# A change to a kernel

A Trainium2 kernel in raw Bass. Each change is traced through the code before it is run; then its result is given, and at the end why.

## The inputs

From the reference program:

~~~python
kernel_name = 'mk_conv_preact_d2_conv_nchw512_r2_f55387'
~~~

The reference program's inputs, by name, type and shape:

~~~text
x: float32 [16, 256, 32, 32]
L0_conv_conv_w: float32 [64, 256, 1, 1]
L0_conv_conv_b: float32 [64]
L0_conv_conv_k_w: float32 [1, 2, 1, 1]
L0_conv_conv_k_b: float32 [1]
L0_conv_conv_k2_w: float32 [1, 2, 1, 1]
L0_conv_conv_k2_b: float32 [1]
L0_conv_conv_kernel_w: float32 [25, 1, 1, 1]
L0_conv_conv_kernel_b: float32 [25]
L0_conv_conv_kernel2_w: float32 [9, 1, 1, 1]
L0_conv_conv_kernel2_b: float32 [9]
L0_conv_adap_bias: float32 [64]
L0_conv_atrous_bias: float32 [64]
L0_conv_fuse_w: float32 [256, 128, 1, 1]
L0_conv_fuse_b: float32 [256]
L1_conv_Wq: float32 [256, 256]
L1_conv_Wkv: float32 [512, 256]
L1_conv_Wout_w: float32 [256, 256]
L1_conv_Wout_b: float32 [256]
L1_conv_rel_h: float32 [31, 16]
L1_conv_rel_w: float32 [31, 16]
~~~

## The kernel

This version passes the check below.

~~~python
from contextlib import ExitStack
import numpy as np
import concourse.bass as bass
from concourse import mybir
F32 = mybir.dt.float32
BF16 = mybir.dt.bfloat16
ALU = mybir.AluOpType
ACT = mybir.ActivationFunctionType
AX = mybir.AxisListType
N, C, H, W = 16, 256, 32, 32
HW = H * W
HALF = HW // 2
NC2 = C // 128
CM = 64
GROUP = 8
EPS = 1e-5
BATCH = 4
BATCHES = N // BATCH
PAIRS = N // 2
PITCH = W + 2
PLANE = (H // 2 + 1) * PITCH
RING = 12
CG, NG = 8, 8
DX = 5
SLOTS = 2 * DX
KP = SLOTS * CG
PASSES = 3
KINDS = 4
TERMS = PASSES * KINDS
SPAN = (H // 2 + 2) * PITCH
RUN = SPAN - 2
GSET = 4 * SPAN
GRING, WRING = 3, 3
QUAD = 32
WSET = PASSES * 4 * QUAD
VALS = 2 * 4 * TERMS
WIN = 16
KEYS = WIN * WIN
IN0, IN1 = 8, 24
CHAINS = ((0, 1, 2, 3), (4, 5, 6, 7), (8, 9, 10, 11), (12, 13), (14,), (15,))
CHAIN_OF = {n: b for b, images in enumerate(CHAINS) for n in images}
EARLY = 3
LATE_AT = 3
BY_VECTOR = ((N - 2, 1), (N - 1, 1))
STATS = [4 * (n + 1) for n in range(N - 2)] + [4 * N - 6, 4 * N - 4]
CONST = 128 + 8 + 8
LOADC = 256 + 80 + 8
def build(nc, x, first, loads, fusion, tables, wkv, wout_t, out):
    with ExitStack() as ctx:
        def sb(name, shape, dt=F32):
            return ctx.enter_context(nc.sbuf_tensor(name, shape, dt))
        def pb(name, size):
            return ctx.enter_context(nc.psum_tensor(name, [128, size], F32))
        def sem(name):
            return ctx.enter_context(nc.semaphore(name))
        xs = sb("xs", [128, N * NC2 * HW])
        fc = sb("fc", [128, 2 + RING * PLANE + PITCH + 2])
        gs = sb("gs", [128, GRING * GSET])
        wd = sb("wd", [128, WRING * WSET])
        y = sb("y", [128, HW])
        cst = sb("cst", [128, CONST])
        used = [2 * GSET]
        def early(*shape):
            size = int(np.prod(shape))
            used[0] += size
            ap = gs[:, used[0] - size:used[0]]
            names = "abcde"[:len(shape)]
            return ap.rearrange(f"p ({' '.join(names)}) -> p {' '.join(names)}", **dict(zip(names, shape)))
        wv, wot, ldc, tm, gx = early(512), early(512), early(LOADC), early(5 * 2 * TERMS), early(NG * N)
        bst, sq = early(BATCH, NC2, 2, 6), early(BATCHES * 4)
        gmean, gneg, gvar, rstd, cenx = (early(BATCHES, BATCH, NC2) for _ in range(5))
        gm, gmr = early(NC2, N), early(BATCHES, NC2, BATCH)
        gmat, eye, sel, gmask = cst[:, 0:128], cst[0:KP, 128:136], ldc[0:CM, 256:336], ldc[0:CM, 336:344]
        cw = ldc[:, 0:256].rearrange("p (c m) -> p c m", c=NC2)
        cb, yb, fb, wb, own, other = (cst[:, a:b] for a, b in (
            (136, 137), (137, 138), (138, 140), (140, 142), (142, 143), (143, 144)))
        fw = sb("fw", [128, 2 * C])
        wk, bk, mix_a, mix_c, mix_d = (tm[0:KP, 2 * TERMS * i:2 * TERMS * (i + 1)] for i in range(5))
        awq = sb("awq", [128, 2 * TERMS])
        cwq = sb("cwq", [128, 2 * TERMS])
        dtq = sb("dtq", [128, 2 * TERMS])
        dall = sb("dall", [128, VALS])
        vals = sb("vals", [128, 2 * VALS])
        gr = sb("gr", [128, NG * N])
        gsum = sb("gsum", [128, NG])
        nwb1 = sb("nwb1", [128, NC2])
        nwb2 = sb("nwb2", [128, NC2])
        wbk = sb("wbk", [128, NC2])
        mv = sb("mv", [128, N, NC2, 2])
        fbias = sb("fbias", [128, N])
        acc = sb("acc", [128, N, NC2, 2])
        blk = sb("blk", [128, N * NC2, 3, 3])
        minus_half = sb("minus_half", [128, NC2 * BATCH])
        b6 = sb("b6", [128, 2, 2, 6])
        mvl = sb("mvl", [128, 2, 2])
        at = sb("at", [128, NC2 * C])
        chain = [sb(f"chain{b}", [128, 216]) for b in range(2)]
        def part(b, o, size):
            return chain[b % 2][:, o:o + size]
        cmean, cneg, cvar, crstd, cshift = ([part(b, 8 * i, 8) for b in range(2)] for i in range(5))
        wrow, wsum, cen, gnw, vec = ([part(b, o, n) for b in range(2)]
                                     for o, n in ((40, 48), (88, 32), (120, 32), (152, 32), (184, 32)))
        wlate = sb("wlate", [128, NC2 * BATCH * CM])
        wsc = [t.rearrange("p (c j m) -> p c j m", c=NC2, j=BATCH)
               for t in (y[:, 0:512], y[:, 512:1024], y[:, 0:512], wlate[:, :])]
        junkl = [wd[:, 512 * b:512 * (b + 1)].bitcast(BF16) for b in range(2)]
        junk = sb("junk", [128, HW], BF16)
        py = [pb(f"py{b}", HW) for b in range(2)]
        pf = pb("pf", NC2 * HW)
        s_const = sem("first_constants_loaded")
        s_fw = sem("fusion_weights_loaded")
        s_tm = sem("tap_tables_loaded")
        s_x = [sem(f"x_loaded{n}") for n in range(N + 1)]
        s_attw = sem("attention_weights_loaded")
        s_gs = [sem(f"shifted_copies_loaded{b}") for b in range(GRING)]
        s_dve = sem("dve_step")
        s_pool = sem("pool_step")
        s_half = sem("minus_half_ready")
        s_bias = sem("statistic_biases_ready")
        s_zero = sem("pads_zeroed")
        s_gin = sem("channel_stats_ready")
        s_xs = sem("x_sums_ready")
        s_gout = sem("group_stats_done")
        s_var = sem("variance_ready")
        s_rstd = sem("rstd_ready")
        s_gmr = sem("shift_ready")
        s_wsc = sem("scaled_weights_ready")
        s_pbias = sem("shift_product_done")
        s_fbias = sem("f_bias_ready")
        s_fmm = sem("f_products_done")
        s_fev = sem("f_stored")
        s_gm = sem("pixel_means_ready")
        s_ybias = sem("fusion_bias_product_done")
        s_fb = sem("fusion_bias_ready")
        s_gmm = sem("g_product_done")
        s_gx = sem("g_spread")
        s_rep = sem("g_copied_to_slots")
        s_gall = sem("g_and_d_ready")
        s_wd0 = sem("first_weights_ready")
        s_wd = sem("weights_ready")
        s_taps = sem("taps_done")
        s_ya = sem("first_half_stored")
        s_y = sem("y_ready")
        s_fuse = sem("fusion_done")
        s_res = sem("x1_part_ready")
        s_stat = sem("x1_statistic_done")
        s_statd = sem("x1_statistic_done_by_vector")
        s_blk = sem("block_sums_ready")
        s_atm = sem("attention_product_done")
        s_at = sem("attention_matrix_ready")
        s_grp = sem("x1_group_sums_done")
        s_cvar = sem("x1_variance_ready")
        s_gnw = sem("window_means_ready")
        s_att = sem("inner_vectors_done")
        s_vec = sem("inner_vectors_stored")
        s_inner = sem("inner_blocks_added")
        s_innerd = sem("inner_blocks_added_by_vector")
        s_store = sem("stored")
        def x1(n, c):
            return xs[:, (n * NC2 + c) * HW:(n * NC2 + c + 1) * HW]
        def image(ap):
            return ap.rearrange("p (r c) -> p r c", c=W)
        def channel_values(t):
            return t.rearrange("p (s j q o) -> p s j q o", s=2, j=PASSES, q=4)
        def table(t, s):
            return t[0:KP, TERMS * s:TERMS * (s + 1)].rearrange("p (j o) -> p j o", j=PASSES).unsqueeze(2).to_broadcast(
                [KP, PASSES, 4, KINDS])
        def per_group(ap):
            return ap.unsqueeze(1).unsqueeze(3).to_broadcast([KP, PASSES, 4, KINDS])
        def g_of(n, s):
            return per_group(gr[0:KP, 4 * N * s + n:4 * N * (s + 1):N])
        def diagonals(h, j0, j1):
            return wd[0:KP, h % WRING * WSET + 128 * j0:h % WRING * WSET + 128 * j1].rearrange("p (t m) -> p t m", m=CG)
        def spread(v, h, j0, j1):
            o = 4 * TERMS * (h % 2)
            return v[:, o + 16 * j0:o + 16 * j1].unsqueeze(2).to_broadcast([KP, 16 * (j1 - j0), CG])
        def eyes(j0, j1):
            return eye.unsqueeze(1).to_broadcast([KP, 16 * (j1 - j0), CG])
        def by_parity(ap):
            return ap.rearrange("p (a t w) -> p t a w", t=2, w=W)
        GSUMS, SHIFT, GPIX, GREP, YBIAS = 0, HALF, 3 * HALF, 3 * HALF + 32, 3 * HALF + 160
        def small(b):
            if b >= EARLY:
                return py[(b - EARLY) % 2][:, 0:HALF]
            return py[CHAINS[b][-1] % 2][:, 0:HALF]
        def products(b):
            if b >= EARLY:
                return py[(b - EARLY) % 2][:, HALF:HW]
            return py[(CHAINS[b][-1] + 1) % 2][:, 0:HALF]
        def quad(r):
            return slice(QUAD * r, QUAD * (r + 1))
        LO, HI = slice(0, 64), slice(64, 128)
        x_v = x.rearrange("n (c p) h w -> p (n c) (h w)", p=128)
        out_v = out.rearrange("n (c p) h w -> p (n c) (h w)", p=128)
        def add_inner(engine, n):
            b = CHAIN_OF[n]
            size = len(CHAINS[b])
            v = vec[b % 2][:, 0:8 * size].rearrange("p (c j w) -> p c j w", c=NC2, j=size)
            j = n - CHAINS[b][0]
            for c in range(NC2):
                img = image(x1(n, c))
                for k in range(2):
                    rows = img[:, IN0 + 8 * k:IN0 + 8 * k + 8, IN0:IN1].rearrange("p r (b c) -> p r b c", b=2)
                    vecs = v[:, c, j, 2 * k:2 * k + 2].unsqueeze(1).unsqueeze(3)
                    ins = engine.tensor_tensor(rows, rows, vecs.to_broadcast([128, 8, 2, 8]), ALU.add)
            return ins
        block = ctx.enter_context(nc.Block())
        @block.sync
        def _(sp):
            sp.dma_start(wv.rearrange("p (k c) -> p k c", k=2),
                         wkv[C:2 * C, :].rearrange("(k p) c -> p k c", p=128)).then_inc(s_attw, 16)
            sp.dma_start(wot.rearrange("p (k o) -> p k o", k=2),
                         wout_t.rearrange("(k p) o -> p k o", p=128)).then_inc(s_attw, 16)
            for n in range(N - 1):
                sp.dma_start(xs[:, n * NC2 * HW:(n + 1) * NC2 * HW].rearrange("p (c f) -> p c f", c=NC2),
                             x_v[:, n * NC2:(n + 1) * NC2, :]).then_inc(s_x[n], 16)
            for c in range(NC2):
                sp.dma_start(x1(N - 1, c), x_v[:, (N - 1) * NC2 + c, :]).then_inc(s_x[N - 1 + c], 16)
            sp.wait_ge(s_zero, 3)
            def copies(h):
                n, part_ = h // 2, h % 2
                sp.wait_ge(s_fev, n + 1)
                if h == 2:
                    sp.wait_ge(s_rep, 1)
                    sp.wait_ge(s_wsc, BATCHES)
                if h >= GRING:
                    sp.wait_ge(s_taps, h - GRING + 1)
                for q in range(4):
                    rows = fc[4 * part_ + q:128:NG, n % RING * PLANE:n % RING * PLANE + RUN]
                    step = rows.ap[0][0]
                    src = bass.AP(rows.tensor, rows.offset, [[step, 2 * CG], [1, DX], [1, RUN]])
                    o = h % GRING * GSET + q * SPAN
                    sp.dma_start(gs[0:KP, o:o + RUN], src).then_inc(s_gs[h % GRING], 16)
            def store_rows(n, r0, r1):
                src = xs[:, n * NC2 * HW:(n + 1) * NC2 * HW].rearrange("p (c f) -> p c f", c=NC2)
                sp.dma_start(out_v[:, n * NC2:(n + 1) * NC2, r0 * W:r1 * W],
                             src[:, :, r0 * W:r1 * W]).then_inc(s_store, 16)
            def outer(n):
                sp.wait_ge(s_res, 4 * n + 4)
                store_rows(n, 0, IN0)
                store_rows(n, IN1, H)
            def inner(n):
                if n < N - 2:
                    sp.wait_ge(s_inner, n + 1)
                else:
                    sp.wait_ge(s_innerd, n - (N - 3))
                store_rows(n, IN0, IN1)
            copies(0)
            copies(1)
            sp.dma_start(fw[:, :], fusion).then_inc(s_fw, 16)
            for n in range(1, N):
                copies(2 * n)
                copies(2 * n + 1)
                if n >= 3:
                    outer(n - 3)
                for b, images in enumerate(CHAINS):
                    if n - images[-1] in (5, 6):
                        for m in images[2 * (n - images[-1] - 5):][:2]:
                            inner(m)
            for n in range(N - 3, N):
                outer(n)
            for m in range(CHAINS[2][0], N):
                inner(m)
            sp.wait_ge(s_store, 16 * 3 * N)
        @block.gpsimd
        def _(pool):
            steps = [0]
            def link(ins):
                steps[0] += 1
                ins.then_inc(s_pool, 1)
                pool.wait_ge(s_pool, steps[0])
            pool.memset(minus_half[:, :], -0.5).then_inc(s_half, 1)
            pool.memset(fc[:, 0:2 + RING * PLANE].rearrange("p (r c) -> p r c", c=2)[:, 0::PITCH // 2, :],
                        0.0).then_inc(s_zero, 1)
            pool.memset(fc[:, 2:2 + RING * PLANE].rearrange("p (i f) -> p i f", i=RING)[:, :, 0:W], 0.0).then_inc(s_zero, 1)
            pool.memset(fc[:, 2 + RING * PLANE:], 0.0).then_inc(s_zero, 1)
            pool.wait_ge(s_half, 1)
            pool.wait_ge(s_const, 32)
            for k in range(BATCHES):
                pool.wait_ge(s_var, k + 1)
                pool.tensor_tensor(rstd[:, k].rearrange("p j c -> p (j c)"), gvar[:, k].rearrange("p j c -> p (j c)"),
                                   minus_half[:, :], ALU.pow).then_inc(s_rstd, 1)
                pool.wait_ge(s_rstd, k + 1)
                pool.tensor_tensor(gmr[:, k].rearrange("p c j -> p j c"), gmean[:, k], rstd[:, k],
                                   ALU.mult).then_inc(s_gmr, 1)
                if k == 2:
                    pool.wait_ge(s_fmm, BATCH)
                pool.tensor_tensor(wsc[k], cw[:, :, 0:CM].unsqueeze(2).to_broadcast([128, NC2, BATCH, CM]),
                                   rstd[:, k].rearrange("p j c -> p c j").unsqueeze(3).to_broadcast(
                                       [128, NC2, BATCH, CM]), ALU.mult).then_inc(s_wsc, 1)
            pool.wait_ge(s_gall, 1)
            def weights(n):
                if n == 2:
                    pool.wait_ge(s_wd0, 3)
                v = vals[0:KP, VALS * (n % 2):VALS * (n % 2 + 1)]
                for s in range(2):
                    ins = pool.tensor_tensor(channel_values(v)[:, s], table(awq, s), g_of(n, s), ALU.mult)
                link(ins)
                link(pool.tensor_tensor(v, v, dall[0:KP, :], ALU.add))
                link(pool.tensor_scalar(v, v, 0.0, None, ALU.max))
                for h in (2 * n, 2 * n + 1):
                    if h >= WRING:
                        pool.wait_ge(s_taps, h - WRING + 1)
                    pool.tensor_tensor(diagonals(h, 0, PASSES), spread(v, h, 0, PASSES), eyes(0, PASSES),
                                       ALU.mult).then_inc(s_wd, 1)
            def window_means(b):
                images = CHAINS[b]
                size = len(images)
                jc = NC2 * size
                blocks = blk[:, NC2 * images[0]:NC2 * (images[-1] + 1)]
                rows = wrow[b % 2][:, 0:6 * jc].rearrange("p (m a b) -> p m a b", a=2, b=3)
                sums = wsum[b % 2][:, 0:4 * jc].rearrange("p (m a b) -> p m a b", a=2, b=2)
                shift = cshift[b % 2][:, 0:jc]
                cens = cen[b % 2][:, 0:4 * jc]
                pool.wait_ge(s_cvar, b + 1)
                pool.tensor_tensor(crstd[b % 2][:, 0:jc], cvar[b % 2][:, 0:jc], minus_half[:, 0:jc], ALU.pow)
                pool.tensor_tensor(shift.rearrange("p (j c) -> p j c", c=NC2),
                                   cmean[b % 2][:, 0:jc].rearrange("p (j c) -> p j c", c=NC2),
                                   wbk[:, :].unsqueeze(1).to_broadcast([128, size, NC2]), ALU.add)
                pool.wait_ge(s_blk, images[-1] + 1)
                link(pool.tensor_tensor(rows, blocks[:, :, 0:2, :], blocks[:, :, 1:3, :], ALU.add))
                link(pool.tensor_tensor(sums, rows[:, :, :, 0:2], rows[:, :, :, 1:3], ALU.add))
                link(pool.tensor_tensor(cens.rearrange("p (m w) -> p m w", w=4),
                                        wsum[b % 2][:, 0:4 * jc].rearrange("p (m w) -> p m w", w=4),
                                        shift.unsqueeze(2).to_broadcast([128, jc, 4]), ALU.subtract))
                pool.tensor_tensor(gnw[b % 2][:, 0:4 * jc].rearrange("p (c j w) -> p j c w", c=NC2, j=size),
                                   cens.rearrange("p (j c w) -> p j c w", c=NC2, j=size),
                                   crstd[b % 2][:, 0:jc].rearrange("p (j c) -> p j c", c=NC2).unsqueeze(3).to_broadcast(
                                       [128, size, NC2, 4]), ALU.mult).then_inc(s_gnw, 1)
            def inner(n):
                pool.wait_ge(s_vec, CHAIN_OF[n] + 1)
                add_inner(pool, n).then_inc(s_inner, 1)
            weights(1)
            for p in range(1, N):
                if p + 1 < N:
                    weights(p + 1)
                for b, images in enumerate(CHAINS[:EARLY]):
                    if images[-1] + 3 == p:
                        window_means(b)
                    if p - images[-1] in (4, 5):
                        for n in images[2 * (p - images[-1] - 4):][:2]:
                            inner(n)
            inner(CHAINS[EARLY][0] - 2)
            window_means(EARLY)
            inner(CHAINS[EARLY][0] - 1)
            for n in CHAINS[EARLY]:
                inner(n)
            window_means(EARLY + 1)
            window_means(EARLY + 2)
        @block.scalar
        def _(act):
            act.dma_start(cst[:, :], first).then_inc(s_const, 16)
            act.dma_start(ldc, loads).then_inc(s_const, 16)
            act.dma_start(tm[0:KP], tables).then_inc(s_tm, 16)
            sums = [0]
            def x_sum(n, c):
                act.wait_ge(s_x[n + c] if n == N - 1 else s_x[n], 16)
                for e, (func, scale) in enumerate(((ACT.Copy, 1.0 / HW), (ACT.Square, HW ** -0.5))):
                    m = sums[0]
                    sums[0] += 1
                    if m >= 2:
                        act.wait_ge(s_xs, m - 1)
                    act.activation(junkl[m % 2], x1(n, c), func, scale=scale,
                                   accum_out=mv[:, n, c, e:e + 1]).then_inc(s_xs, 1)
            def f_bias(k):
                act.wait_ge(s_pbias, k + 1)
                act.activation(fbias[:, BATCH * k:BATCH * (k + 1)], pf[:, SHIFT + BATCH * k:SHIFT + BATCH * (k + 1)],
                               ACT.Identity, scale=-1.0, bias=cb).then_inc(s_fbias, 1)
            def store_f(k, j):
                n = BATCH * k + j
                src = (pf[:, 0:HW] if k == BATCHES - 1 else py[j // 2][:, :])[:, j % 2 * HALF:(j % 2 + 1) * HALF]
                act.wait_ge(s_fmm, n + 1)
                act.wait_ge(s_fbias, k + 1)
                o = 2 + n % RING * PLANE + PITCH
                dst = fc[:, o:o + PLANE - PITCH].rearrange("p (r c) -> p r c", c=PITCH)[:, :, 0:W]
                act.activation(dst, image(src), ACT.Relu, bias=fbias[:, n:n + 1]).then_inc(s_fev, 1)
            act.wait_ge(s_const, 32)
            act.wait_ge(s_zero, 3)
            for k in range(BATCHES):
                if k == 1:
                    act.wait_ge(s_atm, 1)
                    act.activation(at[:, :], pf[:, HW:HW + NC2 * C], ACT.Copy).then_inc(s_at, 1)
                x_sum(BATCH * k + 1, 0)
                x_sum(BATCH * k + 1, 1)
                if k == BATCHES - 1:
                    x_sum(N - 1, 0)
                if k:
                    f_bias(k - 1)
                    for j in range(BATCH):
                        store_f(k - 1, j)
                if k < BATCHES - 1:
                    x_sum(BATCH * k + 3, 0)
            f_bias(BATCHES - 1)
            def store_first(n):
                act.wait_ge(s_taps, 2 * n + 1)
                if n:
                    act.wait_ge(s_fuse, 4 * n)
                for t, mine in enumerate((own, other)):
                    act.activation(y[:, t * HALF:(t + 1) * HALF], py[n % 2][:, 0:HALF], ACT.Copy,
                                   scale=mine).then_inc(s_ya, 1)
            def late_f(first_):
                for h in range(2 * first_, 2 * first_ + 4):
                    act.wait_ge(s_gs[h % GRING], 64 * (h // GRING + 1))
                for j in range(first_, first_ + 2):
                    store_f(BATCHES - 1, j)
            stats = [0]
            def statistics(n, c):
                act.wait_ge(s_res, 4 * n + 2 * c + 2)
                for e, (func, scale, bias) in enumerate(((ACT.Identity, KEYS / HW, nwb1),
                                                         (ACT.Square, KEYS * HW ** -0.5, nwb2))):
                    m = stats[0]
                    stats[0] += 1
                    if m:
                        act.wait_ge(s_stat, m)
                    act.activation(junk[:, :], x1(n, c), func, scale=scale, bias=bias[:, c:c + 1],
                                   accum_out=acc[:, n, c, e:e + 1]).then_inc(s_stat, 1)
            act.wait_ge(s_bias, 1)
            for n in range(N):
                if n == LATE_AT + 1:
                    late_f(2)
                store_first(n)
                if n == 0:
                    late_f(0)
                if n >= 1:
                    for c in range(NC2):
                        if (n - 1, c) not in BY_VECTOR:
                            statistics(n - 1, c)
            statistics(N - 1, 0)
        @block.vector
        def _(dve):
            steps = [0]
            def link(ins):
                steps[0] += 1
                ins.then_inc(s_dve, 1)
                dve.wait_ge(s_dve, steps[0])
            def x_stats(n, cs):
                for c in cs:
                    dve.wait_ge(s_x[n + c] if n == N - 1 else s_x[n], 16)
                    for h in range(2):
                        ins = dve.bn_stats(bst[:, n % BATCH, c, h, :], x1(n, c)[:, h * HALF:(h + 1) * HALF])
                link(ins)
                for c in cs:
                    ins = dve.bn_aggr(mv[:, n, c, :], bst[:, n % BATCH, c, :, :].rearrange("p h s -> p (h s)"))
                link(ins)
            def squares(k):
                m = mv[:, BATCH * k:BATCH * k + 3:2, :, :]
                s = sq[:, 4 * k:4 * k + 4].rearrange("p (j c) -> p j c", c=NC2)
                link(dve.tensor_tensor(s, m[:, :, :, 0], m[:, :, :, 0], ALU.mult))
                dve.tensor_tensor(m[:, :, :, 1], m[:, :, :, 1], s, ALU.add)
            def last_square(k):
                m = mv[:, BATCH * k + 3, 1, :]
                dve.scalar_tensor_tensor(out=m[:, 1:2], in0=m[:, 0:1], scalar=m[:, 0:1], in1=m[:, 1:2],
                                         op0=ALU.mult, op1=ALU.add).then_inc(s_gin, 1)
            def variance(k):
                dve.wait_ge(s_gout, k + 1)
                out2 = pf[:, GSUMS + 16 * k:GSUMS + 16 * (k + 1)].rearrange("p (j c s) -> p j c s", j=BATCH, c=NC2)
                link(dve.tensor_copy(gmean[:, k], out2[:, :, :, 0]))
                link(dve.scalar_tensor_tensor(out=gneg[:, k], in0=gmean[:, k], scalar=-1.0, in1=gmean[:, k],
                                              op0=ALU.mult, op1=ALU.mult))
                dve.scalar_tensor_tensor(out=gvar[:, k], in0=out2[:, :, :, 1], scalar=EPS, in1=gneg[:, k],
                                         op0=ALU.add, op1=ALU.add).then_inc(s_var, 1)
                link(dve.tensor_tensor(cenx[:, k], mv[:, BATCH * k:BATCH * (k + 1), :, 0], gmean[:, k], ALU.subtract))
            def pixel_means(k):
                dve.wait_ge(s_rstd, k + 1)
                dve.tensor_tensor(gm[:, :, BATCH * k:BATCH * (k + 1)].rearrange("p c j -> p j c"), cenx[:, k],
                                  rstd[:, k], ALU.mult).then_inc(s_gm, 1)
            def constants():
                dve.wait_ge(s_tm, 16)
                dve.wait_ge(s_const, 32)
                dve.tensor_scalar(nwb1[:, :], wb, -1.0 * KEYS / HW, None, ALU.mult)
                dve.tensor_scalar(nwb2[:, :], wb, -1.0 * KEYS * HW ** -0.5, None, ALU.mult)
                dve.tensor_scalar(wbk[:, :], wb, float(KEYS), None, ALU.mult).then_inc(s_bias, 1)
                dt = dtq[0:KP, :]
                dve.tensor_tensor(awq[0:KP, :], wk, mix_a, ALU.mult)
                dve.scalar_tensor_tensor(out=cwq[0:KP, :], in0=wk, scalar=1.0 / N, in1=mix_c, op0=ALU.mult, op1=ALU.mult)
                link(dve.tensor_tensor(dt, mix_a, mix_c, ALU.add))
                link(dve.tensor_tensor(dt, dt, bk, ALU.mult))
                dve.tensor_tensor(dt, dt, mix_d, ALU.add)
                link(dve.tensor_tensor(fb, fb, wb, ALU.add))
            for k in range(BATCHES):
                x_stats(BATCH * k, (0, 1))
                if k:
                    variance(k - 1)
                x_stats(BATCH * k + 2, (0, 1))
                if k:
                    pixel_means(k - 1)
                squares(k)
                x_stats(BATCH * k + 3, (1,))
                last_square(k)
                if k == 0:
                    constants()
            variance(BATCHES - 1)
            pixel_means(BATCHES - 1)
            dve.wait_ge(s_gmm, 1)
            dve.scalar_tensor_tensor(out=gx[0:CM].rearrange("p (g n) -> p g n", g=NG),
                                     in0=pf[0:CM, GPIX:GPIX + N].unsqueeze(1).to_broadcast([CM, NG, N]),
                                     scalar=cb[0:CM, :], in1=gmask.unsqueeze(2).to_broadcast([CM, NG, N]),
                                     op0=ALU.add, op1=ALU.mult).then_inc(s_gx, 1)
            dve.wait_ge(s_rep, 1)
            link(dve.tensor_scalar(gr[0:KP, :], pf[0:KP, GREP:GREP + NG * N], 0.0, None, ALU.max))
            v0 = vals[0:KP, 0:VALS]
            da = dall[0:KP, :]
            vs, ds = channel_values(v0), channel_values(da)
            dve.tensor_tensor(vs[:, 0], table(awq, 0), g_of(0, 0), ALU.mult)
            link(dve.reduce_sum(gsum[0:KP, :], gr[0:KP, :].rearrange("p (g n) -> p g n", g=NG), AX.X))
            dve.tensor_tensor(vs[:, 1], table(awq, 1), g_of(0, 1), ALU.mult)
            for s in range(2):
                ins = dve.tensor_tensor(ds[:, s], table(cwq, s), per_group(gsum[0:KP, 4 * s:4 * s + 4]), ALU.mult)
            link(ins)
            for s in range(2):
                ins = dve.tensor_tensor(ds[:, s], ds[:, s], table(dtq, s), ALU.add)
            ins.then_inc(s_gall, 1)
            dve.wait_ge(s_gall, 1)
            link(dve.tensor_tensor(v0, v0, da, ALU.add))
            for h, j0, j1 in ((0, 0, 1), (0, 1, PASSES), (1, 0, PASSES)):
                dve.scalar_tensor_tensor(out=diagonals(h, j0, j1), in0=spread(v0, h, j0, j1), scalar=0.0,
                                         in1=eyes(j0, j1), op0=ALU.max, op1=ALU.mult).then_inc(s_wd0, 1)
            def residual(n):
                for c in range(NC2):
                    rows = by_parity(x1(n, c))
                    for t in range(2):
                        bank = 2 * c + t
                        dve.wait_ge(s_fuse, 4 * n + bank + 1)
                        dve.scalar_tensor_tensor(out=rows[:, t], in0=image(pf[:, bank * HALF:(bank + 1) * HALF]),
                                                 scalar=fb[:, c:c + 1], in1=rows[:, t], op0=ALU.add,
                                                 op1=ALU.add).then_inc(s_res, 1)
            def merge(n):
                dve.wait_ge(s_taps, 2 * n + 2)
                for t, mine in enumerate((other, own)):
                    half = y[:, t * HALF:(t + 1) * HALF]
                    dve.wait_ge(s_ya, 2 * n + t + 1)
                    dve.scalar_tensor_tensor(out=half, in0=py[n % 2][:, HALF:HW], scalar=mine, in1=half,
                                             op0=ALU.mult, op1=ALU.add).then_inc(s_y, 1)
            def block_sums(n, cs=(0, 1)):
                dve.wait_ge(s_res, 4 * n + 4)
                for c in cs:
                    v = image(x1(n, c))[:, 4:28, 4:28]
                    for a in range(3):
                        ins = dve.reduce_sum(blk[:, n * NC2 + c, a, :],
                                             v[:, 8 * a:8 * a + 8, :].rearrange("p r (b c) -> p b r c", b=3), AX.XY)
                if 1 in cs:
                    ins.then_inc(s_blk, 1)
            def statistics(n, c):
                k = BY_VECTOR.index((n, c))
                dve.wait_ge(s_res, 4 * n + 2 * c + 2)
                for h in range(2):
                    ins = dve.bn_stats(b6[:, k, h, :], x1(n, c)[:, h * HALF:(h + 1) * HALF])
                link(ins)
                link(dve.bn_aggr(mvl[:, k, :], b6[:, k, :, :].rearrange("p h s -> p (h s)")))
                a = acc[:, n, c, :]
                link(dve.tensor_scalar(a[:, 0:1], mvl[:, k, 0:1], float(KEYS), wbk[:, c:c + 1], ALU.mult, ALU.subtract))
                link(dve.tensor_scalar(mvl[:, k, 1:2], mvl[:, k, 1:2], float(KEYS * KEYS), None, ALU.mult))
                dve.scalar_tensor_tensor(out=a[:, 1:2], in0=a[:, 0:1], scalar=a[:, 0:1], in1=mvl[:, k, 1:2],
                                         op0=ALU.mult, op1=ALU.add).then_inc(s_statd, 1)
            def group_variance(b):
                jc = NC2 * len(CHAINS[b])
                sums = small(b)
                dve.wait_ge(s_grp, b + 1)
                if b >= 2:
                    dve.wait_ge(s_inner, CHAINS[b - 2][-1] + 1)
                link(dve.tensor_copy(cmean[b % 2][:, 0:jc], sums[:, 0:2 * jc:2]))
                link(dve.scalar_tensor_tensor(out=cneg[b % 2][:, 0:jc], in0=cmean[b % 2][:, 0:jc], scalar=-1.0,
                                              in1=cmean[b % 2][:, 0:jc], op0=ALU.mult, op1=ALU.mult))
                dve.scalar_tensor_tensor(out=cvar[b % 2][:, 0:jc], in0=sums[:, 1:2 * jc:2], scalar=EPS * KEYS * KEYS,
                                         in1=cneg[b % 2][:, 0:jc], op0=ALU.add, op1=ALU.add).then_inc(s_cvar, 1)
            def inner_vectors(b):
                size = 8 * len(CHAINS[b])
                dve.wait_ge(s_att, b + 1)
                dve.tensor_copy(vec[b % 2][:, 0:size], products(b)[:, 0:size]).then_inc(s_vec, 1)
            merge(0)
            dve.wait_ge(s_ybias, 1)
            dve.tensor_tensor(fb, pf[:, YBIAS:YBIAS + NC2], fb, ALU.add).then_inc(s_fb, 1)
            dve.wait_ge(s_fb, 1)
            for n in range(N):
                for b, images in enumerate(CHAINS[:EARLY]):
                    if images[-1] + 2 == n:
                        group_variance(b)
                    if images[-1] + 3 == n:
                        inner_vectors(b)
                if n == N - 1:
                    group_variance(EARLY)
                    statistics(N - 2, 1)
                residual(n)
                if n < N - 1:
                    merge(n + 1)
                    block_sums(n)
            inner_vectors(EARLY)
            statistics(N - 1, 1)
            group_variance(EARLY + 1)
            block_sums(N - 1, (0,))
            inner_vectors(EARLY + 1)
            block_sums(N - 1, (1,))
            group_variance(EARLY + 2)
            dve.wait_ge(s_vec, EARLY + 2)
            add_inner(dve, N - 2).then_inc(s_innerd, 1)
            inner_vectors(EARLY + 2)
            dve.wait_ge(s_vec, EARLY + 3)
            add_inner(dve, N - 1).then_inc(s_innerd, 1)
        @block.tensor
        def _(pe):
            pe.wait_ge(s_const, 32)
            def groups(k):
                pe.wait_ge(s_gin, k + 1)
                pe.wait_ge(s_xs, 6 * (k + 1))
                pe.matmul(pf[:, GSUMS + 16 * k:GSUMS + 16 * (k + 1)], gmat, mv[:, BATCH * k:BATCH * (k + 1)].rearrange("p j c s -> p (j c s)"),
                          start=True, stop=True).then_inc(s_gout, 1)
            def shifts(k):
                pe.wait_ge(s_gmr, k + 1)
                if k:
                    pe.wait_ge(s_fbias, k)
                for c in range(NC2):
                    mm = pe.matmul(pf[:, SHIFT + BATCH * k:SHIFT + BATCH * (k + 1)], cw[:, c, :], gmr[:, k, c, :],
                                   start=(c == 0), stop=(c == NC2 - 1))
                mm.then_inc(s_pbias, 1)
            def f_image(k, j, dst):
                pe.wait_ge(s_wsc, k + 1)
                for c in range(NC2):
                    for t, parts in enumerate((LO, HI)):
                        mm = pe.matmul(dst[parts, :], wsc[k][:, c, j, :], by_parity(x1(BATCH * k + j, c))[:, t],
                                       start=(c == 0), stop=(c == NC2 - 1))
                mm.then_inc(s_fmm, 1)
            def f_early(k, j):
                if k:
                    pe.wait_ge(s_fev, BATCH * (k - 1) + j + 1)
                f_image(k, j, py[j // 2][:, j % 2 * HALF:(j % 2 + 1) * HALF])
            def f_late(j):
                f_image(BATCHES - 1, j, pf[:, j % 2 * HALF:(j % 2 + 1) * HALF])
            def attention_matrix(c):
                for e in range(NC2):
                    mm = pe.matmul(pf[:, HW + C * c:HW + C * (c + 1)], wv[:, C * e + 128 * c:C * e + 128 * (c + 1)],
                                   wot[:, C * e:C * (e + 1)], start=(e == 0), stop=(e == NC2 - 1))
                return mm
            pe.wait_ge(s_attw, 32)
            attention_matrix(0)
            attention_matrix(1).then_inc(s_atm, 1)
            groups(0)
            shifts(0)
            for j in range(BATCH):
                f_early(0, j)
            groups(1)
            shifts(1)
            for j in range(BATCH):
                f_early(1, j)
            groups(2)
            shifts(2)
            f_early(2, 0)
            f_early(2, 1)
            groups(3)
            f_early(2, 2)
            f_early(2, 3)
            pe.wait_ge(s_gm, BATCHES)
            for c in range(NC2):
                mm = pe.matmul(pf[0:CM, GPIX:GPIX + N], cw[:, c, 0:CM], gm[:, c, :], start=(c == 0), stop=(c == NC2 - 1))
            mm.then_inc(s_gmm, 1)
            shifts(3)
            pe.wait_ge(s_gx, 1)
            pe.matmul(pf[0:KP, GREP:GREP + NG * N], sel, gx[0:CM], start=True, stop=True).then_inc(s_rep, 1)
            def round_(n, s, j):
                h = 2 * n + s
                for q in range(4):
                    w0 = h % WRING * WSET + (4 * j + q) * QUAD
                    g0 = h % GRING * GSET + q * SPAN + j * PITCH
                    rows = gs[0:KP, g0:g0 + (H // 2) * PITCH].rearrange("p (r c) -> p r c", c=PITCH)[:, :, 0:W]
                    mm = pe.matmul(py[n % 2][quad(q), s * HALF:(s + 1) * HALF], wd[0:KP, w0:w0 + QUAD], rows,
                                   start=(j == 0), stop=(j == PASSES - 1))
                return mm
            def taps(n, s):
                h = 2 * n + s
                pe.wait_ge(s_gs[h % GRING], 64 * (h // GRING + 1))
                if n:
                    pe.wait_ge(s_wd, h - 1)
                for j in range(PASSES):
                    if n == 0 and s == 0 and j < 2:
                        pe.wait_ge(s_wd0, j + 1)
                    if n == 0 and s == 1 and j == 0:
                        pe.wait_ge(s_wd0, 3)
                    mm = round_(n, s, j)
                mm.then_inc(s_taps, 1)
            def fuse(n):
                pe.wait_ge(s_y, 2 * n + 2)
                if n == 0:
                    pe.wait_ge(s_at, 1)
                    pe.wait_ge(s_fb, 1)
                    pe.wait_ge(s_fev, N - 2)
                if n == LATE_AT:
                    pe.wait_ge(s_fev, N)
                for c in range(NC2):
                    for t in range(2):
                        bank = 2 * c + t
                        if n:
                            pe.wait_ge(s_res, 4 * (n - 1) + bank + 1)
                        pe.matmul(pf[:, bank * HALF:(bank + 1) * HALF],
                                  fw[:, t * C + 128 * c:t * C + 128 * (c + 1)],
                                  y[:, t * HALF:(t + 1) * HALF], start=True, stop=True).then_inc(s_fuse, 1)
            def group_product(b):
                first_, size = CHAINS[b][0], len(CHAINS[b])
                pe.wait_ge(s_stat, STATS[CHAINS[b][-1]])
                pe.matmul(small(b)[:, 0:4 * size], gmat, acc[:, first_:first_ + size].rearrange("p j c s -> p (j c s)"),
                          start=True, stop=True).then_inc(s_grp, 1)
            def attention(b):
                size = 4 * len(CHAINS[b])
                pe.wait_ge(s_gnw, b + 1)
                for o in range(NC2):
                    for c in range(NC2):
                        mm = pe.matmul(products(b)[:, size * o:size * (o + 1)],
                                       at[:, C * c + 128 * o:C * c + 128 * (o + 1)],
                                       gnw[b % 2][:, size * c:size * (c + 1)], start=(c == 0), stop=(c == NC2 - 1))
                mm.then_inc(s_att, 1)
            for n in range(N):
                if n == 0:
                    pe.wait_ge(s_fev, 9)
                elif n == 1:
                    pe.wait_ge(s_fev, 11)
                else:
                    pe.wait_ge(s_ya, 2 * (n - 1))
                for b, images in enumerate(CHAINS[:EARLY]):
                    if images[-1] + 4 == n:
                        pe.wait_ge(s_cvar, b + 1)
                    if images[-1] + 5 == n:
                        pe.wait_ge(s_vec, b + 1)
                taps(n, 0)
                if n == 0:
                    pe.wait_ge(s_fw, 16)
                    for c in range(NC2):
                        mm = pe.matmul(pf[:, YBIAS + c:YBIAS + c + 1], fw[:, 128 * c:128 * (c + 1)], yb,
                                       start=True, stop=True)
                    mm.then_inc(s_ybias, 1)
                    f_late(0)
                    pe.wait_ge(s_fbias, BATCHES)
                    f_late(1)
                    pe.wait_ge(s_fev, 10)
                else:
                    for b, images in enumerate(CHAINS[:EARLY]):
                        if images[-1] + 3 == n:
                            pe.wait_ge(s_ya, 2 * n)
                            group_product(b)
                        if images[-1] + 4 == n:
                            pe.wait_ge(s_ya, 2 * n)
                            attention(b)
                    fuse(n - 1)
                if n == 1:
                    pe.wait_ge(s_fev, 12)
                elif n >= 2:
                    pe.wait_ge(s_y, 2 * (n - 1))
                taps(n, 1)
                if n == LATE_AT:
                    pe.wait_ge(s_res, 4 * (n - 1) + 2)
                    f_late(2)
                    f_late(3)
            pe.wait_ge(s_vec, EARLY)
            group_product(EARLY)
            fuse(N - 1)
            attention(EARLY)
            pe.wait_ge(s_statd, 1)
            group_product(EARLY + 1)
            attention(EARLY + 1)
            pe.wait_ge(s_statd, 2)
            group_product(EARLY + 2)
            attention(EARLY + 2)
def kernel(**inputs):
    import concourse.bacc as bacc
    from concourse.bass_utils import run_bass_kernel_spmd as run
    a = {k: np.ascontiguousarray(v) for k, v in inputs.items()}
    taps1, taps2 = a["L0_conv_conv_kernel_w"].reshape(-1), a["L0_conv_conv_kernel2_w"].reshape(-1)
    bias1, bias2 = a["L0_conv_conv_kernel_b"], a["L0_conv_conv_kernel2_b"]
    mix1 = np.concatenate([a["L0_conv_conv_k_w"].reshape(-1), a["L0_conv_conv_k_b"]])
    mix2 = np.concatenate([a["L0_conv_conv_k2_w"].reshape(-1), a["L0_conv_conv_k2_b"]])
    tables = np.zeros((2, CG, DX, 5, 2, PASSES, 2, 2), np.float32)
    for rho in range(2):
        for dx in range(-2, 3):
            for s in range(2):
                for j in range(PASSES):
                    for b in range(2):
                        dy = rho - 2 + 2 * j - (b ^ s)
                        for kind, (w, bias, mix) in enumerate(((taps1, bias1, mix1), (taps2, bias2, mix2))):
                            if abs(dy) > 2 or kind and (dy % 2 or dx % 2):
                                continue
                            t = (dy + 2) // 2 * 3 + (dx + 2) // 2 if kind else (dy + 2) * 5 + dx + 2
                            for i, v in enumerate((w[t], bias[t], *mix)):
                                tables[rho, :, dx + 2, i, s, j, b, kind] = v
    channel = np.arange(128)
    group_mean = (channel[:, None] // GROUP == channel[None, :] // GROUP).astype(np.float32) / GROUP
    slot_c = np.arange(KP) // DX % CG
    fmap = np.arange(CM)
    sel = np.zeros((128, KP), np.float32)
    sel[:CM] = fmap[:, None] // NG == slot_c[None, :]
    gmask = np.zeros((128, NG), np.float32)
    gmask[:CM] = fmap[:, None] % NG == np.arange(NG)[None, :]
    eye = np.zeros((128, CG), np.float32)
    eye[:KP] = slot_c[:, None] == np.arange(CG)[None, :]
    q, b, kind, c = np.unravel_index(channel, (4, 2, 2, CG))
    order = [CM * kind + NG * c + 4 * (b ^ t) + q for t in range(2)]
    masks = np.stack([b == 0, b == 1], 1).astype(np.float32)
    cw_t = a["L0_conv_conv_w"].reshape(CM, C).T.reshape(NC2, 128, CM).transpose(1, 0, 2)
    cw_2 = np.concatenate([cw_t, cw_t], 2).reshape(128, 256)
    fw_t = a["L0_conv_fuse_w"].reshape(C, 2 * CM).T
    conv_b = a["L0_conv_conv_b"].reshape(CM, 1)
    y_bias = np.concatenate([a["L0_conv_adap_bias"], a["L0_conv_atrous_bias"]])[order[0]].reshape(2 * CM, 1)
    fuse_b = a["L0_conv_fuse_b"].reshape(NC2, 128).T
    wout_b = a["L1_conv_Wout_b"].reshape(NC2, 128).T
    arrays = {
        "x": a["x"],
        "first": np.concatenate([group_mean, eye, np.concatenate([conv_b, conv_b], 0), y_bias, fuse_b,
                                 wout_b, masks], 1),
        "loads": np.concatenate([cw_2, sel, gmask], 1),
        "fusion": np.concatenate([fw_t[order[0]], fw_t[order[1]]], 1),
        "tables": tables.reshape(KP, 5 * 2 * TERMS),
        "wkv": a["L1_conv_Wkv"],
        "wout_t": a["L1_conv_Wout_w"].T,
    }
    arrays = {k + "_dram": np.ascontiguousarray(v) for k, v in arrays.items()}
    nc = bacc.Bacc("TRN2", target_bir_lowering=False, num_devices=1)
    args = [nc.dram_tensor(k, v.shape, mybir.dt.from_np(v.dtype), kind="ExternalInput").ap()
            for k, v in arrays.items()]
    out = nc.dram_tensor("out_dram", (N, C, H, W), F32, kind="ExternalOutput").ap()
    build(nc, *args, out)
    return run(nc, [arrays], core_ids=[0]).results[0]["out_dram"]
~~~

## The check

Each version is built for the chip and then run in the instruction-level simulator with its race detector on. The run must end, and the outputs must be finite and agree with the reference within bounds. A version can fail by a data race, a semaphore race, a deadlock, NaN or inf, wrong values, a read of memory that it has not written, or a refusal by the build. The simulator fills memory that was never written with NaN and refuses most reads of bytes that still belong to an earlier tile.

## Change 1, to the kernel above

~~~diff
--- before.py
+++ after.py
@@ -635,13 +635,17 @@
             attention_matrix(1).then_inc(s_atm, 1)
             groups(0)
             shifts(0)
-            for j in range(BATCH):
-                f_early(0, j)
+            f_early(0, 0)
+            f_early(0, 1)
+            f_early(0, 2)
             groups(1)
+            f_early(0, 3)
             shifts(1)
-            for j in range(BATCH):
-                f_early(1, j)
+            f_early(1, 0)
+            f_early(1, 1)
             groups(2)
+            f_early(1, 2)
+            f_early(1, 3)
             shifts(2)
             f_early(2, 0)
             f_early(2, 1)
~~~

### Trace

1. The diff has one hunk, in the tensor block's prologue.
   - `f_early(0, 3)` moves from before `groups(1)` to after it, still ahead of `shifts(1)`.
   - `f_early(1, 2)` and `f_early(1, 3)` move from before `groups(2)` to after it, still ahead of `shifts(2)`.
   - Touched: pf bank 0 (GSUMS) and bank 1 (SHIFT), the py halves, and semaphores s_gin, s_xs, s_gout, s_gmr, s_fbias, s_pbias, s_wsc, s_fmm, s_fev. No shape, operand or buffer changes.

2. PSUM placement of the moved products. `f_early(0, 3)` writes `py[1][:, 512:1024]`. `groups(1)` writes `pf[:, 16:32]` in pf bank 0. The two are different banks, and both run on the tensor engine, where the Trainium skill's page on TensorE says matmuls start and complete in program order. No bank overlap arises from swapping them.

3. Does `groups(1)` now overwrite bank 0 while Vector reads it? The read is `variance(0)`, on `pf[:, 0:16]`. Vector runs `variance(0)` inside k=1 before `last_square(1)`, which raises s_gin to 2. `variance(0)` also ends in `link(...)`, which waits for completion. `pe.wait_ge(s_gin, k + 1)` with k=1 waits for 2, so that closes it. For `groups(2)` the value is 3 and the order is the same.

4. Waits of `groups(1)`: `pe.wait_ge(s_gin, 2)` and `pe.wait_ge(s_xs, 6 * (k + 1))`, which is s_xs >= 12. Only `x_sum` increments s_xs, twice per call. Scalar's loop by hand:
   - k=0: `x_sum(1,0)`, `x_sum(1,1)`, then, as k is zero, no stores, then `x_sum(3,0)`. s_xs reaches 6.
   - k=1: wait s_atm >= 1 and copy `at`; `x_sum(5,0)`, `x_sum(5,1)`. s_xs reaches 10.
   - Still k=1: `f_bias(0)`, then `store_f(0, 0)` to `store_f(0, 3)`, and only after them `x_sum(7,0)`, which takes s_xs to 12.

5. What do the four stores wait for? `store_f` has `act.wait_ge(s_fmm, n + 1)`, so `store_f(0, 3)` waits for s_fmm >= 4. s_fmm is incremented only at the end of `f_image`, once per image. In the changed order, PE has issued `f_early(0,0)`, `(0,1)` and `(0,2)` before `groups(1)`, so s_fmm is at most 3. The fourth increment comes from `f_early(0, 3)`, which stands behind `groups(1)` in the same PE stream.

6. Closing the cycle: PE sits at s_xs >= 12 with s_xs at 10. Scalar sits at s_fmm >= 4 with s_fmm at 3. Is there any other producer for either? The f products of `f_late` also increment s_fmm, but they come later on PE. No Vector or Pool line touches s_xs. Scalar's stream is in order, so `x_sum(7,0)` cannot pass the blocked store. The cycle has no exit and does not depend on timing.

7. Was this cycle absent before the move? Formerly `f_early(0, 3)` preceded `groups(1)`. It needs only s_wsc >= 1, from Pool's k=0 trip, which depends on `groups(0)` with s_xs >= 6. Thus s_fmm reached 4, Scalar passed the store, and s_xs reached 12. The `groups(3)` placement in the middle of `f_early(2, *)` is different: in Scalar's k=3 trip `x_sum(13,0)`, `x_sum(13,1)` and `x_sum(15,0)` all precede `f_bias(2)` and the stores, so 18 + 6 = 24 is reached without s_fmm 12. For k=1 the third sum follows the stores.

8. Second moved pair: `groups(2)` waits for s_xs >= 18, whose last two increments come from `x_sum(11,0)`, after `store_f(1, 3)` with s_fmm >= 8. Before `groups(2)` PE has issued `f_early(1,0)` and `(1,1)`, giving s_fmm 6. This is the same kind of cycle, with Scalar stopped at `store_f(1, 2)` on s_fmm >= 7; it would be met later and is never reached.

9. Other places: `shifts(1)` waits s_gmr >= 2 and s_fbias >= 1. `f_bias(0)` needs s_pbias >= 1 from `shifts(0)`, which precedes everything moved, so it closes. `f_early(1, j)` waits s_fev >= j + 1, from the stores of k=0; it is only reachable past step 6.

10. Before the block, nothing reads unwritten bytes or races: the first three images store normally, and the remaining engines stall downstream. Vector waits at `variance(1)` for s_gout >= 2, Pool for s_var >= 2, and sync for later s_fev counts. The forecast is a certain mutual wait between PE at `groups(1)` and Scalar at `store_f(0, 3)`, on every schedule, ahead of the second cycle at `groups(2)`.

Verdict before the run: it deadlocks (chance of passing: 2 in 100).

### Result

The version deadlocked.

~~~text
DeadlockException: Deadlock detected!
simulate(): machine quiescent with 41 timeline(s) still parked — deadlock:
  core 0 I-1117: parked on SemWait { wait: SyncWait { sync_type: semaphore, id: 131, ant_name: Some("group_stats_done"), wait_mode: sem_ge_imm, wait_value: Some(2), wait_reg: None }, receive_overhead_ns: 7 }
  core 0 I-1655: parked on SemWait { wait: SyncWait { sync_type: semaphore, id: 130, ant_name: Some("x_sums_ready"), wait_mode: sem_ge_imm, wait_value: Some(12), wait_reg: None }, receive_overhead_ns: 29 }
  core 0 I-359: parked on SemWait { wait: SyncWait { sync_type: semaphore, id: 132, ant_name: Some("variance_ready"), wait_mode: sem_ge_imm, wait_value: Some(2), wait_reg: None }, receive_overhead_ns: 35 }
[cut]
~~~

## Trying a fix

Steps 4 to 6 found it: I-1655, parked on "x_sums_ready" for 12, matches `groups(1)`; I-1117 and I-359 wait for counts of 2 downstream. The third sum must precede the stores, in every trip; reordering Scalar keeps the moved products and also cures step 8.

~~~diff
--- before.py
+++ after.py
@@ -383,12 +383,9 @@
                 x_sum(BATCH * k + 1, 0)
                 x_sum(BATCH * k + 1, 1)
-                if k == BATCHES - 1:
-                    x_sum(N - 1, 0)
+                x_sum(BATCH * k + 3, 0)
                 if k:
                     f_bias(k - 1)
                     for j in range(BATCH):
                         store_f(k - 1, j)
-                if k < BATCHES - 1:
-                    x_sum(BATCH * k + 3, 0)
             f_bias(BATCHES - 1)
             def store_first(n):
~~~

Scalar now brings `s_xs` to 12 before `store_f(0, 3)`, and to 18 before the stores of batch 1, so both moved group products can pass. The sums keep their order and count, and image 15 stays where it was. `x_sum(7, 0)` needs only its load and earlier sums. The remaining risk is a hazard the deadlock hid; the waits on `s_fmm`, `s_fev` and `s_gmr` all appear to close, so it weighs little. Chance of passing: 94 in 100.

The patched version passed the check.

The run confirms that the cycle at `groups(1)` is gone and that `groups(2)` passes too; the patched version was not run on a chip. The patch cures the fault and keeps the moved products. "must precede the stores, in every trip" is too strong: before `store_f(0, 3)` and `store_f(1, 2)` is enough. Given up is overlap: the stores of batches 0 and 1 now also wait behind the loads of images 7 and 11.

## Why change 1 failed

The deciding rule comes from the code: each engine runs its own stream in order, so a wait can be met only by increments that no stream holds behind that wait. Before the change all four products of batch 0 stood ahead of `groups(1)`, and all four of batch 1 ahead of `groups(2)`, and this protected Scalar's late third sum.

A chip would hang too (not run): the waits depend on no simulator rule, and the Trainium skill's page on debugging hangs names an unsatisfiable set of semaphore waits as a usual cause.

The trace in hindsight. Steps 4 to 6 decided it, and their counts recount correctly. The message also fits step 10's Vector and Pool waits.

Step 10 is false where it says "sync for later s_fev counts". Three stores complete, so `s_fev` is 3 and `copies(2)` passes its wait for 2; sync then parks on `sp.wait_ge(s_rep, 1)`.

Step 8's second cycle at `groups(2)` holds in the code but is never reached, so the failing run does not test it. The patched version does not have it: `s_xs` reaches 18 before `f_bias(1)` and the stores of batch 1.

To carry over. When a wait is moved ahead of instructions that raise semaphores in an in-order stream, list the increments the wait still needs, and check that no stream supplying them is first stopped, directly or through other streams, on an increment now issued behind that wait.
